# A change to a kernel

A Trainium2 kernel in raw Bass. Each change is traced through the code before it is run; then its result is given, and at the end why.

## The inputs

From the reference program:

~~~python
kernel_name = 'mk_adaln_d1_jaxref_r4_6dfda8'
~~~

The reference program's inputs, by name, type and shape:

~~~text
L0_attn_x: float32 [2, 2048, 256]
L0_attn_W_qkv: float32 [768, 256]
L0_attn_b_qkv: float32 [768]
L0_attn_W_out: float32 [256, 256]
L0_attn_b_out: float32 [256]
L0_ffn_W1: float32 [256, 1024]
L0_ffn_b1: float32 [1024]
L0_ffn_A1: float32 [3, 256, 8]
L0_ffn_B1: float32 [3, 8, 1024]
L0_ffn_R1: float32 [256, 3]
L0_ffn_W2: float32 [1024, 256]
L0_ffn_b2: float32 [256]
L0_ffn_A2: float32 [3, 1024, 8]
L0_ffn_B2: float32 [3, 8, 256]
L0_ffn_R2: float32 [1024, 3]
L0_c: float32 [2, 256]
L0_wmod: float32 [256, 1536]
~~~

## The kernel

This version passes the check below. Parts that the changes do not touch are left out, as marked.

~~~python
from contextlib import ExitStack
import concourse.bass as bass
from concourse import mybir
P = 128
F32 = mybir.dt.float32
F32R = mybir.dt.float32r
BF16 = mybir.dt.bfloat16
ALU = mybir.AluOpType
ACT = mybir.ActivationFunctionType
AX = mybir.AxisListType.X
B, S, D = 2, 2048, 256
NH, HD = 16, 16
FF = 1024
E, R = 3, 8
ER = E * R
ZC = ER + E
ZP = ZC + 1
LR = 96
KC, FC = D // P, FF // P
T = B * S
BLK = 512
TT = BLK // P
NBLK = T // BLK
# ... lines 24 to 27 left out
HG = NH // GH
NG = B * HG
NJ = S // BLK
STACK = 64
MROWS = 2
ROWS = STACK - MROWS
UNITS = [(g, J) for g in range(NG) for J in (range(NJ) if g % 2 == 0 else range(NJ - 1, -1, -1))]
NU = len(UNITS)
STEPS = [(u, t) for u, (g, J) in enumerate(UNITS) for t in range(4 * (J + 1))]
NS = len(STEPS)
FIRST = {u: min(n for n in range(NS) if STEPS[n][0] == u) for u in range(NU)}
LAST = {u: max(n for n in range(NS) if STEPS[n][0] == u) for u in range(NU)}
LAST_OF_G = {g: max(LAST[u] for u in range(NU) if UNITS[u][0] == g) for g in range(NG)}
# ... lines 41 to 45 left out
def diagonal(n):
    u, t = STEPS[n]
    return t >= 4 * UNITS[u][1]
def max_events():
    tiles = []
    for u, (g, J) in enumerate(UNITS):
        mine = [(u, r, (p,), cb, BLK, False) for r in range(4) for p in range(2) for cb in range(J)]
        for r in range(4):
            mine += [(u, r, ps, J, (r + 1) * P, True) for ps in (((0, 1),) if r < 2 else ((0,), (1,)))]
        tiles += [("max",) + m for m in mine]
    ends = {max(i for i, m in enumerate(tiles) if m[1] == u): u for u in range(NU)}
    events = []
    for i, m in enumerate(tiles):
        events.append(m)
        for lag, kind in ((4, "turn"), (3, "low"), (2, "high"), (1, "neg")):
            if i - lag in ends:
                events.append((kind, ends[i - lag]))
    for lag in range(1, 5):
        for k, kind in ((1, "neg"), (2, "high"), (3, "low"), (4, "turn")):
# ... lines 65 to 83 stand in the diff
def blocks_of(g):
# ... lines 85 to 99 stand in the diff
    return FIRST_LOAD[g] + PARTS * (max(blocks_of(g).index(j) for j in range(J + 1)) + 1) + 2
def slots():
    ready = [0]
    for e in range(NF):
        ready.append(ready[-1] + fill_work(e))
    at = [0]
    for n in range(NS):
        at.append(at[-1] + step_work(n))
    ends = {u: max(1, FIRST[u] - LEAD) for u in range(1, NU)}
    done = TURN_FILL[0] + 1 + 4
    out = [range(0, done)]
    for n in range(NS):
        pace = max([0] + [(ready[TURN_FILL[u] + 1] - ready[done]) / (at[ends[u]] - at[n])
                          for u in range(1, NU) if ends[u] > n])
        upto, first = ready[done] + pace * step_work(n), done
        while done < NF and ready[done + 1] <= upto + fill_work(done) / 2 and loaded_before(done) <= n:
            done += 1
        if n + 1 == NS:
# ... lines 118 to 125 stand in the diff
STORE_R = {g: min(NS, LAST_OF_G[g] + PV_LAG + 10) for g in range(NG)}
BLOCKS = [J for J in range(NJ)] + [NJ + J for J in range(NJ - 1, -1, -1)]
W_PIECES = 8
W_STEP, W_FROM = 6, 10
CLEARS = 16
def until(eng, sem, count):
    if count > 0:
        eng.wait_ge(sem, count)
def build_program(nc, x, cT, wmod, wqkvT, bqkv, bv, woutT, bout, w1, b1, ar1, bl1, w2, b2, ar2, bl2, out):
    qk_parts = nc.dram_tensor("qk_parts", [2, 2, D, T], F32, kind="Internal").ap()
    o_all = nc.dram_tensor("o_all", [B, HG, P, S], F32, kind="Internal").ap()
    rden_rows = nc.dram_tensor("rden_rows", [B, NJ, NH, BLK], F32, kind="Internal").ap()
    with ExitStack() as whole:
        def sem(name):
            return whole.enter_context(nc.semaphore(name))
        ps = whole.enter_context(nc.psum_tensor("ps", [P, 8, BLK], F32))
        base = (nc.sbuf_base + 31) // 32 * 32
        class Region:
            def __init__(self, start):
                self.at = start
            def __call__(self, name, shape, dt=F32):
                size = 2 if dt == BF16 else 4
                for n in shape[1:]:
                    size *= n
                t = nc.alloc_sbuf_tensor_at(name, shape, dt, offset=self.at)
                self.at += (size + 31) // 32 * 32
                return t
            def pair(self, name, shape):
                return tuple(self(f"{name}_{h}", shape, F32R) for h in ("hi", "lo"))
        keep = Region(base)
        wout_p = keep.pair("wout", [P, KC, D])
        ar1_p = keep.pair("ar1", [P, KC, ZP])
        bl1_s = keep("bl1_s", [LR, FF], F32R)
        bl2_s = keep("bl2_s", [LR, D], F32R)
        b1_sb = keep("b1_sb", [P, FC])
        gates = keep("gates", [P, 2, B, D])
# ... lines 162 to 164 left out
        ident = keep("ident", [P, P])
# ... lines 166 to 182 left out
        kst, qst = [stacks("kst0", [P, 2, S], F32R)], [stacks("qst0", [P, 2, S], F32R)]
# ... lines 184 to 204 left out
        parts = a("parts", [P, 2, 2, 2 * KC, BLK], F32R)
# ... lines 206 to 210 left out
        w1_p = w.pair("w1", [P, KC, FF])
        w2_p = w.pair("w2", [P, FC, D + ZP])
# ... lines 213 to 251 stand in the diff
        c_in, wmod_in, wqkv_in, bias_in = sem("c_in"), sem("wmod_in"), sem("wqkv_in"), sem("bias_in")
        small_in, pad_in, x_in = sem("small_in"), sem("pad_in"), [sem(f"x_in{q}") for q in range(2)]
        consts, tables, padded, exp_c, silu_done = sem("consts"), sem("tables"), sem("padded"), sem("exp_c"), sem("silu_done")
        setup, w_hi, w_lo = sem("setup"), sem("w_hi"), sem("w_lo")
        small_hi, small_lo = sem("small_hi"), sem("small_lo")
# ... lines 257 to 266 left out
        fill_done, max_red, neg_done, m_high, m_low = (
            sem("fill_done"), sem("max_red"), sem("neg_done"), sem("m_high"), sem("m_low"))
        m_in = [sem(f"m_in{q}") for q in range(2)]
        st_done, exp_done, pv_done, o_out = (
            sem("st_done"), sem("exp_done"), sem("pv_done"), sem("o_out"))
        o_stored = [sem(f"o_stored{q}") for q in range(2)]
        rden_done = sem("rden_done")
        rden_stored = [sem(f"rden_stored{q}") for q in range(2)]
# ... lines 275 to 281 stand in the diff
        (zg_set, o_norm, o_hi, o_lo, p_done, xbias_done, x1_done, x1b_done, var2, std2, xhat2_done, xT2,
         h2_out, h2_lo, z1_done, z1_sub, z1_exp, zg1_done, zg1_turned, zg1_copied, f1_done, f1_out, hid_lo_done,
# ... lines 284 to 290 left out
        T_BANK, V_BANK, QK_BANK, COL_BANK = 0, 2, 4, 7
        S_BANK, L_BANK, L_BUFS, O_BANK = 0, 4, 3, 7
        H_BANK, Y_BANK = 2, 4
# ... lines 294 to 310 left out
        def product(pe, out, lhs, rhs, chunks, start=True, stop=True):
            for k in range(chunks):
                for n, (i, j) in enumerate(PASSES):
                    last = pe.matmul(out, lhs(i, k), rhs(j, k), start=(start and k == 0 and n == 0),
                                     stop=(stop and k == chunks - 1 and n == len(PASSES) - 1))
            return last
# ... lines 317 to 340 left out
        with nc.Block() as block:
            @block.sync
            def _(sp):
# ... lines 344 to 412 left out
                def load_w(k):
                    until(sp, ffn_lo, 2 * k)
                    cols = slice(k % (W_PIECES // KC) * (KC * FF // W_PIECES), (k % (W_PIECES // KC) + 1) * (KC * FF // W_PIECES))
                    r0 = k // (W_PIECES // KC) * P
                    sp.dma_start(w1_in[:], w1[r0:r0 + P, cols]).then_inc(w_in, 16)
                    sp.dma_start(w2_in[:, 0:D], w2[k * P:(k + 1) * P, :]).then_inc(w_in, 16)
                    sp.dma_start(w2_in[:, D:D + ZC], ar2[k * P:(k + 1) * P, :]).then_inc(w_in, 16)
# ... lines 420 to 430 stand in the diff
                    sp.dma_start(xs2[:, q], xb_in[n]).then_inc(x2_in[q], 16)
                for n in range(NS):
# ... lines 433 to 460 left out
                for g in range(NG):
                    if STORE_R[g] == NS:
                        store_rden(g)
# ... lines 464 to 473 stand in the diff
                        load(i + 3)
# ... lines 475 to 477 left out
            def _(pool):
# ... lines 479 to 574 left out
                for n in range(NS):
                    if n % W_STEP == 5 and 0 <= n // W_STEP - W_FROM < W_PIECES:
                        split_w(n // W_STEP - W_FROM)
                    for g in range(NG - 2):
                        if n == LAST_OF_G[g] + PV_LAG + 2:
# ... lines 580 to 586 stand in the diff
                    pool.tensor_tensor(xs2[:, q], xs2[:, q], boutg[:, b:b + 1, :].broadcast_to((P, TT, D)),
                                       ALU.add).then_inc(xbias_done, 1)
# ... lines 589 to 592 left out
                def base_y(i):
                    q = i % 2
                    pool.wait_ge(y_gated, i + 1)
                    pool.wait_ge(x1b_done, i + 1)
# ... lines 597 to 607 stand in the diff
                pool.tensor_tensor(hT2[0][1][:], hf2[:], hT2[0][0][:].bitcast(F32), ALU.subtract).then_inc(h2_lo, 1)
# ... lines 609 to 618 left out
            def _(pe):
# ... lines 620 to 681 left out
                def mask_queries(bank, col):
                    for half in range(2):
                        for par in range(2):
                            rows = slice(par * STACK, (par + 1) * STACK)
# ... lines 686 to 688 left out
                def mask_keys(heads):
                    for half in range(2):
                        for n, h in heads:
                            rows = slice(h % 2 * STACK, (h % 2 + 1) * STACK)
                            last = pe.matmul(ps[:, L_BANK + (4 * n + h) % L_BUFS, 0:P], eye_h[rows, half, :],
# ... lines 694 to 709 stand in the diff
                                     ident[:]).then_inc(fill_done, 1)
                        return
# ... lines 712 to 731 stand in the diff
                        for par in range(2):
# ... lines 733 to 744 stand in the diff
                        g, J = UNITS[u]
# ... lines 746 to 749 left out
                        rows = slice(h % 2 * STACK, h % 2 * STACK + ROWS + MROWS)
# ... lines 751 to 758 left out
                def values(n, part=None):
# ... lines 760 to 776 left out
                    if part != 0:
                        last.then_inc(pv_done, 1)
                pe.wait_ge(h_out, NBLK * 2 * KC)
# ... lines 780 to 823 stand in the diff
                    pe.wait_ge(xhat2_done, i + 1)
                    for k in range(KC):
                        for t in range(TT):
                            last = pe.transpose(ps[:, T_BANK + k, t * P:(t + 1) * P],
# ... lines 828 to 852 stand in the diff
                    for e, (u, v, m) in enumerate(order):
                        if t == 0 and (u, v) != (0, 1):
# ... lines 855 to 862 stand in the diff
                    pe.wait_ge(zg2_copied, i + 1)
                    pe.wait_ge(y_gated, i + 1)
                    for t in range(TT):
# ... lines 866 to 882 stand in the diff
                            turn_gated(1, i - 1, zg2_done, zg2_turned)
# ... lines 884 to 901 left out
            def _(act):
# ... lines 903 to 942 left out
                def copy_out(u):
                    act.wait_ge(pv_done, LAST[u] + 1)
                    until(act, o_stored[u % 2], 16 * O_DMAS * (u // 2))
                    act.copy(o_sb[:, u % 2, :], ps[:, O_BANK, :]).then_inc(o_out, 1)
# ... lines 947 to 956 stand in the diff
                        i = 4 * n + h
                        act.wait_ge(st_done, i + 1)
                        act.activation(prob[:, n % P_BUFS, h, 0:width], ps[:, L_BANK + i % L_BUFS, 0:width],
# ... lines 960 to 970 stand in the diff
                        act.wait_ge(xT2, (i - 1) * KC + k + 1)
                        until(act, h2_lo, i)
# ... lines 973 to 1005 stand in the diff
                        if m == 5 and i + 1 < NBLK:
# ... lines 1007 to 1014 stand in the diff
                ready = Links(dve, setup)
# ... lines 1016 to 1019 left out
                def rescale(n):
# ... lines 1021 to 1089 left out
                def negative(u):
                    J = UNITS[u][1]
# ... lines 1092 to 1107 left out
                def invert(g):
                    for q in range(2):
                        dve.wait_ge(o_stored[q], 16 * O_DMAS * NJ // 2 * (g + 1))
# ... lines 1111 to 1119 stand in the diff
                                             gates[:, 0, b:b + 1, :].broadcast_to((P, TT, D)), ALU.mult)
                def add_x(i):
# ... lines 1122 to 1140 left out
                def front_modulate(e):
                    b = BLOCKS[0] // NJ
                    dve.wait_ge(fill_done, e + 1)
                    for k in range(KC):
                        last = dve.tensor_scalar(hf2[:, k, :], ps[:, S_BANK + 2 * (e % 2) + k, :],
                                                 mod[:, b, 2, k:k + 1], mod[:, b, 3, k:k + 1], ALU.mult, ALU.add)
# ... lines 1147 to 1152 stand in the diff
                        while INVERT[done] < SLOT_OF[FILL_OF[i]] - 1:
# ... lines 1154 to 1166 left out
                    if ev[0] == "rescale":
# ... lines 1168 to 1211 stand in the diff
                    dve.wait_ge(z2_done, i + 1)
# ... lines 1213 to 1216 left out
                def result(i):
# ... lines 1218 to 1222 left out
                    dve.tensor_tensor(y[:, q], y[:, q], y_low[:], ALU.add).then_inc(y_done, 1)
                attention_over(dve)
# ... lines 1225 to 1237 stand in the diff
                    if back:
                        result(i - 1)
# ... lines 1240 to 1255 left out
def kernel(**inputs):
# ... lines 1257 to 1272 left out
    for name in _NAMES:
        arr = np.ascontiguousarray(laid[name])
        arrays[f"in_{name}"] = arr
        args.append(nc.dram_tensor(f"in_{name}", arr.shape, mybir.dt.from_np(arr.dtype), kind="ExternalInput").ap())
# ... lines 1277 to 1280 left out
~~~

## The check

Each version is built for the chip and then run in the instruction-level simulator with its race detector on. The run must end, and the outputs must be finite and agree with the reference within bounds. A version can fail by a data race, a semaphore race, a deadlock, NaN or inf, wrong values, a read of memory that it has not written, or a refusal by the build. The simulator fills memory that was never written with NaN and refuses most reads of bytes that still belong to an earlier tile.

## Change 1, to the kernel above

~~~diff
--- before.py
+++ after.py
@@ -65,19 +65,14 @@
             if k >= lag and len(tiles) - 1 + lag - k in ends:
                 events.append((kind, ends[len(tiles) - 1 + lag - k]))
     return events
-def with_front(events):
-    def tile(u, k):
-        return [i for i, ev in enumerate(events) if ev[:2] == ("max", u)][k]
-    at = {tile(NU - 3, 17): ("project", 0), tile(NU - 2, 6): ("rescale", 0), tile(NU - 1, 0): ("turn_x", 0)}
-    return [x for i, ev in enumerate(events) for x in ([at[i]] if i in at else []) + [ev]]
-EVENTS = with_front(max_events())
-FILLS = [i for i, ev in enumerate(EVENTS) if ev[0] in ("max", "turn", "project", "turn_x")]
-FILL_OF = {i: e for e, i in enumerate(FILLS)}
+EARLY_H = 4
+FRONT = [(285, ("project", 0)), (290, ("rescale", 0)), (292, ("turn_x", 0)), (295, ("route", 0)), (297, ("weigh", 0)),
+         (299, ("gates", 0))] + [(302 + 4 * m, ("hidden", m)) for m in range(EARLY_H)]
+FRONT_FILLS = ("project", "turn_x", "route", "gates", "hidden")
+EVENTS = max_events()
+FILLS = [i for i, ev in enumerate(EVENTS) if ev[0] in ("max", "turn")]
 NF = len(FILLS)
-LAST_FILL = {u: max(e for e, i in enumerate(FILLS) if EVENTS[i][:2] == ("max", u)) for u in range(NU)}
 TURN_FILL = {u: next(e for e, i in enumerate(FILLS) if EVENTS[i] == ("turn", u)) for u in range(NU)}
-TURN_X_FILL = next(e for e, i in enumerate(FILLS) if EVENTS[i][0] == "turn_x")
-LOAD_FRONT, ROOT_FRONT = LAST_OF_G[NG - 3] + 22, FIRST[NU - 4] + 14
 LEAD = 3
 PART_DMAS, PARTS = 3, 4
 FIRST_LOAD = {1: 2} | {g: LAST_OF_G[g - 2] + 1 for g in range(2, NG)}
@@ -85,15 +80,11 @@
     return [J for h, J in UNITS if h == g]
 def fill_work(e):
     ev = EVENTS[FILLS[e]]
-    if ev[0] in ("project", "turn_x"):
-        return 4000 if ev[0] == "project" else 1100
     return 300 if ev[0] == "turn" else 2 * len(ev[3]) * ev[5] + 60
 def step_work(n):
     return BLK - skip_of(n) + 512
 def loaded_before(e):
     ev = EVENTS[FILLS[e]]
-    if ev[0] in ("project", "turn_x"):
-        return LAST_OF_G[NG - 2] + 4
     g, J = UNITS[ev[1]]
     if ev[0] == "turn" or g < 1:
         return 0
@@ -118,8 +109,35 @@
             done = NF
         out.append(range(first, done))
     return out
-ORDER = slots()
+def with_front(order):
+    slot_of = {FILLS[e]: s for s, es in enumerate(order) for e in es}
+    events, slots, todo = [], [], list(FRONT)
+    for i, ev in enumerate(EVENTS):
+        while i in slot_of and todo and todo[0][0] + 1 < slot_of[i]:
+            slots.append(todo[0][0] + 1)
+            events.append(todo.pop(0)[1])
+        slots.append(slot_of[i] if i in slot_of else None)
+        events.append(ev)
+    for n, ev in todo:
+        slots.append(n + 1)
+        events.append(ev)
+    return events, slots
+EVENTS, slots_of_events = with_front(slots())
+FILLS = [i for i, ev in enumerate(EVENTS) if ev[0] in ("max", "turn") + FRONT_FILLS]
+FILL_OF = {i: e for e, i in enumerate(FILLS)}
+NF = len(FILLS)
+ORDER = [[e for e, i in enumerate(FILLS) if slots_of_events[i] == s] for s in range(NS + 1)]
 SLOT_OF = {e: s for s, es in enumerate(ORDER) for e in es}
+LAST_FILL = {u: max(e for e, i in enumerate(FILLS) if EVENTS[i][:2] == ("max", u)) for u in range(NU)}
+TURN_FILL = {u: next(e for e, i in enumerate(FILLS) if EVENTS[i] == ("turn", u)) for u in range(NU)}
+FRONT_FILL = {EVENTS[i]: e for e, i in enumerate(FILLS) if EVENTS[i][0] in FRONT_FILLS}
+TURN_X_FILL = FRONT_FILL["turn_x", 0]
+LOAD_FRONT = LAST_OF_G[NG - 3] + 22
+ROOT_FRONT, GATE_FRONT = SLOT_OF[FRONT_FILL["project", 0]] + 3, SLOT_OF[FRONT_FILL["route", 0]] + 1
+HIDDEN_STEP = {SLOT_OF[FRONT_FILL["hidden", m]]: m for m in range(EARLY_H)}
+def pieces_of(es):
+    parts = {"project": TT, "route": TT, "turn_x": KC, "hidden": KC}
+    return [(e, k) for e in es for k in range(parts.get(EVENTS[FILLS[e]][0], 1))]
 STORE_M = {u: SLOT_OF[TURN_FILL[u]] for u in range(NU)}
 STORE_O = {u: min(NS, LAST[u] + PV_LAG + 2) for u in range(NU)}
 INVERT = {g: min(NS, LAST_OF_G[g] + PV_LAG + 8) for g in range(NG)}
@@ -213,39 +231,63 @@
         bufs_at = w.at
         kst.append(w("kst1", [P, 2, S], F32R))
         qst.append(w("qst1", [P, 2, S], F32R))
+        vw_at = w.at
         vw = w("vw", [P, 2, S // P, GH, 2 * HD])
         prob = w("prob", [P, P_BUFS, GH, BLK])
         o_sb = w("o_sb", [P, 2, BLK])
+        w_in_at = w.at
         w1_in = w("w1_in", [P, KC * FF // W_PIECES])
         w2_in = w("w2_in", [P, D + ZP])
         assert w.at <= nc.sbuf_usable_end, w.at
         room = Region(rest_at)("room", [P, 4, 2 * B * D])
         f = Region(v_at)
         xs2 = f("xs2", [P, 2, TT, D])
-        o_raw = f("o_raw", [P, 2, KC, BLK])
-        rd = f("rd", [P, 2, KC, BLK])
+        o_raw_at = f.at
+        o_raw = [f(f"o_raw{q}", [P, KC, BLK]) for q in range(2)]
+        rd_at = f.at
+        rd = [f(f"rd{q}", [P, KC, BLK]) for q in range(2)]
         oT = f.pair("oT", [P, KC, BLK])
         x1 = f("x1", [P, 2, TT, D])
         x1b = f("x1b", [P, 2, TT, D])
+        xhat2_at = f.at
         xhat2 = f("xhat2", [P, TT, D])
+        hf2_at = f.at
         hf2 = f("hf2", [P, KC, BLK])
         hT2 = [f.pair("hT2_0", [P, KC, BLK])]
         assert f.at <= rest_at
         f = Region(bufs_at)
         HRING = 4
         hidf = f("hidf", [P, HRING, BLK])
-        hid = f.pair("hid", [P, FC, BLK])
+        hid = [f("hid_hi", [P, FC, BLK], F32R)]
+        y_low = f("y_low", [P, TT, D])
+        zgT1 = f("zgT1", [LR, 2, BLK], F32R)
+        assert f.at == vw_at
+        y = f("y", [P, 2, TT, D])
+        hid.append(f("hid_lo", [P, FC, BLK], F32R))
         gmax = f("gmax", [P, TT])
         gexp = f("gexp", [P, TT, E])
         gsum = f("gsum", [P, TT])
         zf = f("zf", [P, TT, ER])
         zg = f("zg", [P, 2, TT, LR])
-        zgT1 = f("zgT1", [LR, 2, BLK], F32R)
         zgT2 = f("zgT2", [LR, BLK], F32R)
         hT2.append(f.pair("hT2_1", [P, KC, BLK]))
-        y_low = f("y_low", [P, TT, D])
-        y = f("y", [P, 2, TT, D])
         assert f.at <= nc.sbuf_usable_end, f.at
+        over = Region(vw_at)
+        hid_front = [over.pair(f"hid_{m}", [P, BLK]) for m in range(2)]
+        for m, at in ((2, o_raw_at), (3, rd_at)):
+            hid_front.append(Region(at).pair(f"hid_{m}", [P, BLK]))
+        zg_front = Region(xhat2_at)("zg_front", [P, TT, LR])
+        hidf_front = Region(hf2_at)("hidf_front", [P, KC, BLK])
+        over = Region(w_in_at)
+        zgT_front = over("zgT_front", [LR, BLK], F32R)
+        z_front = over("z_front", [P, TT, 32])
+        zf_front = over("zf_front", [P, TT, ER])
+        gexp_front = over("gexp_front", [P, TT, E])
+        gmax_front = over("gmax_front", [P, TT])
+        gsum_front = over("gsum_front", [P, TT])
+        assert over.at <= nc.sbuf_usable_end
+        def hid_at(i, m, h):
+            return hid_front[m][h][:] if i == 0 and m < EARLY_H else hid[h][:, m, :]
         xb_in = x.rearrange("(n t p) d -> n p t d", t=TT, p=P)
         out_b = out.rearrange("(n t p) d -> n p t d", t=TT, p=P)
         o_feat = o_all.rearrange("c g (h v r) t -> c v (g h) r t", v=2, r=HD)
@@ -275,7 +317,8 @@
         vw_set, v_wide = sem("vw_set"), sem("v_wide")
         w_in = sem("w_in")
         ffn_hi, ffn_lo, bound = sem("ffn_hi"), sem("ffn_lo"), sem("bound")
-        front_hi = sem("front_hi")
+        front_hi, front_sub, front_exp, front_zg, front_out = (
+            sem("front_hi"), sem("front_sub"), sem("front_exp"), sem("front_zg"), sem("front_out"))
         o_in = [sem(f"o_in{q}") for q in range(2)]
         x2_in = [sem(f"x2_in{q}") for q in range(2)]
         y_stored = [sem(f"y_stored{q}") for q in range(2)]
@@ -420,11 +463,13 @@
                 def load(i):
                     n, q = BLOCKS[i], i % 2
                     until(sp, o_lo, i - 1)
+                    if i == 2:
+                        sp.wait_ge(z2_done, 1)
                     for k in range(KC):
-                        sp.dma_start(o_raw[:, q, k, :],
+                        sp.dma_start(o_raw[q][:, k, :],
                                      o_feat[n // NJ, 0, k * 8:(k + 1) * 8, :,
                                             n % NJ * BLK:(n % NJ + 1) * BLK]).then_inc(o_in[q], 16)
-                        sp.dma_start(rd[:, q, k, :],
+                        sp.dma_start(rd[q][:, k, :],
                                      rden_rows[n // NJ, n % NJ, k * 8:(k + 1) * 8, :].unsqueeze(1)
                                      .broadcast_to((8, HD, BLK))).then_inc(o_in[q], 16)
                     until(sp, x1_done, i - 1)
@@ -464,10 +509,10 @@
                 def store(i):
                     sp.wait_ge(y_done, i + 1)
                     sp.dma_start(out_b[BLOCKS[i]], y[:, i % 2]).then_inc(y_stored[i % 2], 16)
-                load(2)
                 for q in range(2):
                     sp.wait_ge(o_stored[q], 16 * O_DMAS * NU // 2)
                     sp.wait_ge(rden_stored[q], 16 * NG // 2)
+                load(2)
                 for i in range(NBLK):
                     store(i)
                     if i + 3 < NBLK:
@@ -580,7 +625,7 @@
                             widen(g + 2)
                 def normalise_o(i):
                     pool.wait_ge(o_in[i % 2], (i // 2 + 1) * 16 * 2 * KC)
-                    pool.tensor_tensor(o_raw[:, i % 2], o_raw[:, i % 2], rd[:, i % 2], ALU.mult).then_inc(o_norm, 1)
+                    pool.tensor_tensor(o_raw[i % 2][:], o_raw[i % 2][:], rd[i % 2][:], ALU.mult).then_inc(o_norm, 1)
                 def biases(i):
                     q, b = i % 2, BLOCKS[i] // NJ
                     pool.wait_ge(x2_in[q], (i // 2 + 1) * 16)
@@ -597,11 +642,16 @@
                     pool.tensor_tensor(y[:, q], y[:, q], x1b[:, q], ALU.add).then_inc(y_based, 1)
                 normalise_o(0)
                 pool.wait_ge(o_norm, 1)
-                pool.tensor_copy(oT[0][:], o_raw[:, 0]).then_inc(o_hi, 1)
+                pool.tensor_copy(oT[0][:], o_raw[0][:]).then_inc(o_hi, 1)
                 pool.wait_ge(o_hi, 1)
-                pool.tensor_tensor(oT[1][:], o_raw[:, 0], oT[0][:].bitcast(F32), ALU.subtract).then_inc(o_lo, 1)
+                pool.tensor_tensor(oT[1][:], o_raw[0][:], oT[0][:].bitcast(F32), ALU.subtract).then_inc(o_lo, 1)
                 biases(0)
                 normalise_o(1)
+                pool.wait_ge(o_norm, 2)
+                pool.wait_ge(fill_done, FRONT_FILL["project", 0] + 1)
+                pool.tensor_copy(oT[0][:], o_raw[1][:]).then_inc(o_hi, 1)
+                pool.wait_ge(o_hi, 2)
+                pool.tensor_tensor(oT[1][:], o_raw[1][:], oT[0][:].bitcast(F32), ALU.subtract).then_inc(o_lo, 1)
                 pool.wait_ge(max_red, TURN_X_FILL + 1)
                 pool.tensor_copy(hT2[0][0][:], hf2[:]).then_inc(front_hi, 1)
                 pool.wait_ge(front_hi, 1)
@@ -694,16 +744,17 @@
                                              mask_kh[rows, half, :], start=False, stop=True, skip_group_check=True)
                             if half == 1:
                                 last.then_inc(st_done, 1)
-                def output(bank):
-                    for t in range(TT):
+                def output(bank, ts=range(TT)):
+                    for t in ts:
                         last = product(pe, ps[:, bank + t // 2, t % 2 * D:(t % 2 + 1) * D],
                                        lambda i, k: oT[i][:, k, t * P:(t + 1) * P],
                                        lambda i, k: wout_p[i][:, k, :], KC)
                     return last
-                def fill(e):
+                def fill(e, k):
                     ev = EVENTS[FILLS[e]]
                     bank = S_BANK + 2 * (e % 2)
-                    until(pe, max_red, e - 1)
+                    if k == 0:
+                        until(pe, max_red, e - 1)
                     if ev[0] == "turn":
                         pe.wait_ge(m_low, ev[1] + 1)
                         pe.transpose(ps[:, bank, 0:P], mparts[:].bitcast(F32),
@@ -712,20 +763,44 @@
                     if ev[0] == "project":
                         pe.wait_ge(o_lo, 1)
                         pe.wait_ge(small_lo, 4)
-                        output(bank).then_inc(fill_done, 1)
+                        last = output(bank, (k,))
+                        if k == TT - 1:
+                            last.then_inc(fill_done, 1)
                         return
                     if ev[0] == "turn_x":
                         pe.wait_ge(xhat2_done, 1)
-                        for k in range(KC):
-                            for t in range(TT):
-                                last = pe.transpose(ps[:, bank + k, t * P:(t + 1) * P],
-                                                    xhat2[:, t, k * P:(k + 1) * P], ident[:])
+                        for t in range(TT):
+                            last = pe.transpose(ps[:, bank + k, t * P:(t + 1) * P],
+                                                xhat2[:, t, k * P:(k + 1) * P], ident[:])
+                        if k == KC - 1:
+                            last.then_inc(fill_done, 1)
+                        return
+                    if ev[0] == "route":
+                        pe.wait_ge(h2_lo, 1)
+                        last = routed(0, bank, k)
+                        if k == TT - 1:
+                            last.then_inc(fill_done, 1)
+                        return
+                    if ev[0] == "gates":
+                        pe.wait_ge(front_zg, 1)
+                        for t in range(TT):
+                            last = pe.transpose(ps[0:LR, bank, t * P:(t + 1) * P], zg_front[:, t, :], ident[:])
                         last.then_inc(fill_done, 1)
+                        return
+                    if ev[0] == "hidden":
+                        m = ev[1]
+                        pe.wait_ge(max_red, FRONT_FILL["gates", 0] + 1)
+                        pe.wait_ge(ffn_lo, 2 * W_PIECES)
+                        product(pe, ps[:, bank, :], lambda v, c: w1_p[v][:, k, m * P:(m + 1) * P],
+                                lambda v, c: hT2[0][v][:, k, :], 1, start=(k == 0), stop=False)
+                        if k == KC - 1:
+                            pe.matmul(ps[:, bank, :], bl1_s[:, m * P:(m + 1) * P], zgT_front[:],
+                                      start=False, stop=True).then_inc(fill_done, 1)
                         return
                     _, u, r, pairs, cb, width, on_diagonal = ev
                     g, J = UNITS[u]
-                    q, k = qst[g % 2], kst[g % 2]
-                    if e == 0 or EVENTS[FILLS[e - 1]][0] == "turn" or EVENTS[FILLS[e - 1]][1] != u:
+                    q, keys = qst[g % 2], kst[g % 2]
+                    if e == 0 or EVENTS[FILLS[e - 1]][0] != "max" or EVENTS[FILLS[e - 1]][1] != u:
                         for j in range(J + 1):
                             pe.wait_ge(kq_in[g % 2][j], 16 * K_DMAS * (g // 2 + 1))
                     for at, p in enumerate(pairs):
@@ -733,12 +808,22 @@
                             rows = slice(par * STACK, par * STACK + ROWS)
                             last = pe.matmul(ps[:, bank + par, at * width:(at + 1) * width],
                                              q[rows, p, J * BLK + r * P:J * BLK + (r + 1) * P],
-                                             k[rows, p, cb * BLK:cb * BLK + width],
+                                             keys[rows, p, cb * BLK:cb * BLK + width],
                                              start=(at == 0), stop=True, skip_group_check=(at > 0))
                     if on_diagonal:
                         for at in range(len(pairs)):
                             last = mask_queries(bank, (at + 1) * width - P)
                     last.then_inc(fill_done, 1)
+                def routed(i, bank, t):
+                    return product(pe, ps[:, bank, t * 32:t * 32 + ZP],
+                                   lambda v, k: hT2[i % 2][v][:, k, t * P:(t + 1) * P],
+                                   lambda v, k: ar1_p[v][:, k, :], KC)
+                def hidden_front(m):
+                    pe.wait_ge(max_red, NF)
+                    product(pe, ps[:, H_BANK + m % 2, :], lambda v, k: w1_p[v][:, k, m * P:(m + 1) * P],
+                            lambda v, k: hT2[0][v][:, k, :], KC, stop=False)
+                    pe.matmul(ps[:, H_BANK + m % 2, :], bl1_s[:, m * P:(m + 1) * P], zgT_front[:],
+                              start=False, stop=True).then_inc(f1_done, 1)
                 def logits(*heads):
                     for n, h in heads:
                         u, t = STEPS[n]
@@ -780,44 +865,49 @@
                 pe.wait_ge(v_out, NBLK)
                 pe.wait_ge(tables, 12)
                 for e in ORDER[0]:
-                    fill(e)
+                    fill(e, 0)
                 pe.wait_ge(qk_lo, NBLK * 2 * KC)
                 for n in range(0, NS, 2):
-                    es = [*ORDER[1 + n], *ORDER[2 + n]]
+                    each = [pieces_of(ORDER[1 + n]), pieces_of(ORDER[2 + n])]
+                    both = each[0] + each[1]
                     u = STEPS[n][0]
-                    if not diagonal(n) and n > FIRST[u] and len(es) <= 4:
+                    if not diagonal(n) and n > FIRST[u] and len(both) <= 4:
                         logits((n, 0), (n, 1))
-                        for e in es[0:1]:
-                            fill(e)
+                        for piece in both[0:1]:
+                            fill(*piece)
                         logits((n, 2))
                         values(n - 2, 0)
                         logits((n, 3), (n + 1, 0))
-                        for e in es[1:2]:
-                            fill(e)
+                        for piece in both[1:2]:
+                            fill(*piece)
                         values(n - 2, 1)
                         logits((n + 1, 1))
-                        for e in es[2:3]:
-                            fill(e)
+                        for piece in both[2:3]:
+                            fill(*piece)
                         logits((n + 1, 2), (n + 1, 3))
                         values(n - 1)
-                        for e in es[3:]:
-                            fill(e)
+                        for piece in both[3:]:
+                            fill(*piece)
                     else:
                         for m in (n, n + 1):
+                            mine = each[m - n]
+                            cut = 1 if m + 1 in HIDDEN_STEP else 2
                             if m >= PV_LAG:
                                 values(m - PV_LAG)
                             logits((m, 0), (m, 1))
-                            for e in ORDER[1 + m][:2]:
-                                fill(e)
+                            for piece in mine[:cut]:
+                                fill(*piece)
                             logits((m, 2), (m, 3))
-                            for e in ORDER[1 + m][2:]:
-                                fill(e)
+                            for piece in mine[cut:]:
+                                fill(*piece)
+                hidden_front(EARLY_H)
                 values(NS - 2)
+                hidden_front(EARLY_H + 1)
                 values(NS - 1)
                 def project_out(i):
                     pe.wait_ge(o_hi, i + 1)
                     pe.wait_ge(o_lo, i + 1)
-                    until(pe, zg1_copied, i)
+                    until(pe, zg1_copied, i - 1)
                     until(pe, zg2_copied, i - 1)
                     output(T_BANK).then_inc(p_done, 1)
                 def turn_x(i):
@@ -828,25 +918,24 @@
                                                 xhat2[:, t, k * P:(k + 1) * P], ident[:])
                         last.then_inc(xT2, 1)
                 def route_in(i):
-                    until(pe, h2_out, i * 2 * KC)
+                    pe.wait_ge(h2_out, i * 2 * KC)
                     pe.wait_ge(h2_lo, i + 1)
                     for t in range(TT):
-                        last = product(pe, ps[:, T_BANK, t * 32:t * 32 + ZP],
-                                       lambda v, k: hT2[i % 2][v][:, k, t * P:(t + 1) * P],
-                                       lambda v, k: ar1_p[v][:, k, :], KC)
+                        last = routed(i, T_BANK, t)
                     last.then_inc(z1_done, 1)
                 def turn_gated(v, i, ready, turned):
-                    pe.wait_ge(ready, i + 1)
+                    pe.wait_ge(ready, i + v)
                     for t in range(TT):
                         last = pe.transpose(ps[0:LR, T_BANK + 1 - v, t * P:(t + 1) * P], zg[:, v, t, :],
                                             ident[:])
                     last.then_inc(turned, 1)
                 def hidden(i, m):
-                    until(pe, f1_out, i * 2 * FC + 2 * (m - 1) if m >= 2 else i * 2 * FC)
+                    pe.wait_ge(f1_out, i * 2 * FC + 2 * (m - 1) if m >= 2 else i * 2 * FC)
                     product(pe, ps[:, H_BANK + m % 2, :], lambda v, k: w1_p[v][:, k, m * P:(m + 1) * P],
                             lambda v, k: hT2[i % 2][v][:, k, :], KC, stop=False)
                 def hidden_low_rank(i, m):
-                    pe.matmul(ps[:, H_BANK + m % 2, :], bl1_s[:, m * P:(m + 1) * P], zgT1[:, i % 2, :],
+                    gated = zgT_front[:] if i == 0 else zgT1[:, i % 2, :]
+                    pe.matmul(ps[:, H_BANK + m % 2, :], bl1_s[:, m * P:(m + 1) * P], gated,
                               start=False, stop=True).then_inc(f1_done, 1)
                 def down(i, t):
                     order = [(0, v, m) for m in range(FC) for v in range(2)] + [(1, 0, m) for m in range(FC)]
@@ -855,8 +944,8 @@
                             if u == 0:
                                 pe.wait_ge(f1_out, i * 2 * FC + 2 * (m + 1))
                             else:
-                                pe.wait_ge(hid_lo_done, i * FC + m + 1)
-                        last = pe.matmul(ps[:, Y_BANK + t, 0:D + ZP], hid[u][:, m, t * P:(t + 1) * P],
+                                until(pe, hid_lo_done, i * FC + m + 1 - EARLY_H)
+                        last = pe.matmul(ps[:, Y_BANK + t, 0:D + ZP], hid_at(i, m, u)[:, t * P:(t + 1) * P],
                                          w2_p[v][:, m, :], start=(e == 0), stop=(e == len(order) - 1))
                     return last
                 def down_low_rank(i):
@@ -866,17 +955,19 @@
                         last = pe.matmul(ps[:, Y_BANK + t, 0:D], zgT2[:, t * P:(t + 1) * P], bl2_s[:],
                                          start=True, stop=True)
                     last.then_inc(y_psum, 1)
-                pe.wait_ge(small_lo, 4)
-                pe.wait_ge(ffn_lo, 2 * W_PIECES)
-                route_in(0)
+                project_out(1)
+                for m in range(EARLY_H + 2, FC):
+                    hidden(0, m)
+                    hidden_low_rank(0, m)
                 for i in range(NBLK):
-                    hidden(i, 0)
-                    turn_gated(0, i, zg1_done, zg1_turned)
-                    hidden(i, 1)
-                    pe.wait_ge(zg1_copied, i + 1)
-                    hidden_low_rank(i, 0)
-                    hidden_low_rank(i, 1)
-                    for m in range(2, FC):
+                    if i >= 1:
+                        hidden(i, 0)
+                        turn_gated(0, i, zg1_done, zg1_turned)
+                        hidden(i, 1)
+                        pe.wait_ge(zg1_copied, i)
+                        hidden_low_rank(i, 0)
+                        hidden_low_rank(i, 1)
+                    for m in range(2, FC if i >= 1 else 0):
                         hidden(i, m)
                         hidden_low_rank(i, m)
                         if m == 2 and i >= 1:
@@ -947,10 +1038,24 @@
                 def root2(i):
                     act.wait_ge(var2, i + 1)
                     act.activation(rstd2[:], mv2[:, :, 1], ACT.Sqrt, bias=eps[:]).then_inc(std2, 1)
+                def early_hidden_out(m, part):
+                    e = FRONT_FILL["hidden", m]
+                    act.wait_ge(fill_done, e + 1)
+                    if part == 0:
+                        if m >= 2:
+                            act.wait_ge(max_red, FRONT_FILL["hidden", m - 2] + 1)
+                        if m == 0:
+                            act.wait_ge(pv_done, LAST_OF_G[NG - 2] + 1)
+                    dst = hidf_front[:, m % 2, :] if part == 0 else hid_at(0, m, 0)
+                    act.activation(dst, ps[:, S_BANK + 2 * (e % 2), :], ACT.Relu,
+                                   bias=b1_sb[:, m:m + 1]).then_inc(f1_out, 1)
                 first_stage_over(act)
                 for n in range(NS):
                     if n == ROOT_FRONT:
                         root2(0)
+                    if n == GATE_FRONT:
+                        act.wait_ge(front_sub, 1)
+                        act.activation(gexp_front[:], gexp_front[:], ACT.Exp).then_inc(front_exp, 1)
                     width = BLK - skip_of(n)
                     until(act, pv_done, n - P_BUFS + 1)
                     for h in range(GH):
@@ -960,11 +1065,13 @@
                                        ACT.Exp).then_inc(exp_done, 1)
                         if h == 1 and n - PV_LAG in UNIT_AT_END:
                             copy_out(UNIT_AT_END[n - PV_LAG])
+                        if n in HIDDEN_STEP and h % 2 == 1:
+                            early_hidden_out(HIDDEN_STEP[n], h // 2)
                 copy_out(NU - 1)
                 def o_high(i):
                     act.wait_ge(o_norm, i + 1)
                     until(act, p_done, i - 1)
-                    act.copy(oT[0][:], o_raw[:, i % 2]).then_inc(o_hi, 1)
+                    act.copy(oT[0][:], o_raw[i % 2][:]).then_inc(o_hi, 1)
                 def modulate2(i):
                     b = BLOCKS[i] // NJ
                     for k in range(KC):
@@ -973,33 +1080,33 @@
                         for dst in (hf2[:, k, :], hT2[i % 2][0][:, k, :]):
                             act.activation(dst, ps[:, T_BANK + k, :], ACT.Identity, bias=mod[:, b, 3, k:k + 1],
                                            scale=mod[:, b, 2, k:k + 1]).then_inc(h2_out, 1)
-                def exponentials(i, sub, exp_done):
-                    act.wait_ge(sub, i + 1)
+                def exponentials(i, sub, exp_done, count):
+                    act.wait_ge(sub, i + count)
                     act.activation(gexp[:], gexp[:], ACT.Exp).then_inc(exp_done, 1)
                 def gated_in(i):
-                    act.wait_ge(zg1_turned, i + 1)
+                    act.wait_ge(zg1_turned, i)
                     act.copy(zgT1[:, i % 2, :], ps[0:LR, T_BANK + 1, :]).then_inc(zg1_copied, 1)
                 def gated_down(i):
                     act.wait_ge(zg2_turned, i + 1)
                     until(act, y_psum, i)
                     act.copy(zgT2[:], ps[0:LR, T_BANK, :]).then_inc(zg2_copied, 1)
                 def hidden_out(i, m):
-                    act.wait_ge(f1_done, i * FC + m + 1)
+                    act.wait_ge(f1_done, i * FC + m + 1 - EARLY_H)
                     if m == 0:
                         until(act, z2_done, i)
-                    until(act, hid_lo_done, i * FC + m - HRING + 1 if m >= HRING else i * FC)
-                    for dst in (hidf[:, m % HRING, :], hid[0][:, m, :]):
+                    until(act, hid_lo_done, (i * FC + m - HRING + 1 if m >= HRING else i * FC) - EARLY_H)
+                    for dst in (hidf[:, m % HRING, :], hid_at(i, m, 0)):
                         act.activation(dst, ps[:, H_BANK + m % 2, :], ACT.Relu,
                                        bias=b1_sb[:, m:m + 1]).then_inc(f1_out, 1)
                 attention_over(act)
-                exponentials(0, z1_sub, z1_exp)
                 for i in range(NBLK):
                     if i >= 1:
-                        exponentials(i - 1, z2_sub, z2_exp)
-                    if i + 1 < NBLK:
+                        exponentials(i - 1, z2_sub, z2_exp, 1)
+                    if 1 <= i < NBLK - 1:
                         o_high(i + 1)
-                    gated_in(i)
-                    for m in range(FC):
+                    if i >= 1:
+                        gated_in(i)
+                    for m in range(0 if i >= 1 else EARLY_H, FC):
                         hidden_out(i, m)
                         if m == 2 and i >= 1:
                             gated_down(i - 1)
@@ -1007,8 +1114,8 @@
                             root2(i + 1)
                     if i + 1 < NBLK:
                         modulate2(i + 1)
-                        exponentials(i + 1, z1_sub, z1_exp)
-                exponentials(NBLK - 1, z2_sub, z2_exp)
+                        exponentials(i + 1, z1_sub, z1_exp, 0)
+                exponentials(NBLK - 1, z2_sub, z2_exp, 1)
                 gated_down(NBLK - 1)
             @block.vector
             def _(dve):
@@ -1111,9 +1218,21 @@
                     until(dve, rden_stored[g % 2], 16 * (g // 2))
                     dve.reciprocal(rden[:, g % 2, :], den[:, g % 2, :]).then_inc(rden_done, 1)
                 link = Links(dve, dve3)
+                def weighed(z, gexp, gsum, zf, zg):
+                    link(dve.tensor_reduce(gsum[:], gexp[:], AX, ALU.add))
+                    link(dve.reciprocal(gsum[:], gsum[:]))
+                    link(dve.scalar_tensor_tensor(out=gexp[:], in0=gexp[:], scalar=1.0 / R,
+                                                  in1=gsum[:].unsqueeze(2).broadcast_to((P, TT, E)),
+                                                  op0=ALU.mult, op1=ALU.mult))
+                    link(dve.tensor_tensor(zf[:].rearrange("p t (e r) -> p t e r", r=R),
+                                           z[:, :, 0:ER].rearrange("p t (e r) -> p t e r", r=R),
+                                           gexp[:].unsqueeze(3).broadcast_to((P, TT, E, R)), ALU.mult))
+                    link(dve.tensor_copy(zg[:, :, 0:ER].bitcast(F32R), zf[:]), wait=False)
+                    link(dve.tensor_copy(zg[:, :, 32:32 + ER].bitcast(F32R), zf[:]))
+                    return dve.tensor_tensor(zg[:, :, 64:64 + ER].bitcast(F32R), zf[:], zg[:, :, 0:ER], ALU.subtract)
                 def low_o(i):
                     dve.wait_ge(o_hi, i + 1)
-                    dve.tensor_tensor(oT[1][:], o_raw[:, i % 2], oT[0][:].bitcast(F32), ALU.subtract).then_inc(o_lo, 1)
+                    dve.tensor_tensor(oT[1][:], o_raw[i % 2][:], oT[0][:].bitcast(F32), ALU.subtract).then_inc(o_lo, 1)
                 def gated(i, bank):
                     q, b = i % 2, BLOCKS[i] // NJ
                     return dve.tensor_tensor(x1[:, q], ps[:, bank:bank + 2, :].rearrange("p a (t d) -> p (a t) d", t=2),
@@ -1147,6 +1266,28 @@
                         if k < KC - 1:
                             link(last, wait=False)
                     last.then_inc(max_red, 1)
+                def front_route(e):
+                    dve.wait_ge(fill_done, e + 1)
+                    dve.wait_ge(ffn_lo, 2 * W_PIECES)
+                    dve.tensor_copy(z_front[:], ps[:, S_BANK + 2 * (e % 2), 0:TT * 32].rearrange(
+                        "p (t c) -> p t c", c=32)).then_inc(max_red, 1)
+                    dve.wait_ge(max_red, e + 1)
+                    lv = z_front[:, :, ER:ZC]
+                    link(dve.tensor_reduce(gmax_front[:], lv, AX, ALU.max))
+                    dve.tensor_tensor(gexp_front[:], lv, gmax_front[:].unsqueeze(2).broadcast_to((P, TT, E)),
+                                      ALU.subtract).then_inc(front_sub, 1)
+                def front_weigh():
+                    dve.wait_ge(fill_done, TURN_X_FILL + 1)
+                    link(dve.memset(zg_front[:], 0.0))
+                    dve.wait_ge(front_exp, 1)
+                    weighed(z_front, gexp_front, gsum_front, zf_front, zg_front[:]).then_inc(front_zg, 1)
+                def front_gates(e):
+                    dve.wait_ge(fill_done, e + 1)
+                    dve.tensor_copy(zgT_front[:], ps[0:LR, S_BANK + 2 * (e % 2), :]).then_inc(max_red, 1)
+                def front_hidden(e, m):
+                    dve.wait_ge(f1_out, 2 * m + 2)
+                    dve.tensor_tensor(hid_at(0, m, 1), hidf_front[:, m % 2, :], hid_at(0, m, 0).bitcast(F32),
+                                      ALU.subtract).then_inc(max_red, 1)
                 done = 0
                 for i, ev in enumerate(EVENTS):
                     if ev[0] == "max":
@@ -1168,44 +1309,42 @@
                         standardise_x1(0)
                     if ev[0] == "turn_x":
                         front_modulate(FILL_OF[i])
+                    if ev[0] == "route":
+                        front_route(FILL_OF[i])
+                    if ev[0] == "weigh":
+                        front_weigh()
+                    if ev[0] == "gates":
+                        front_gates(FILL_OF[i])
+                    if ev[0] == "hidden":
+                        front_hidden(FILL_OF[i], ev[1])
                 for g in range(done, NG):
                     invert(g)
                 def low2(i):
                     dve.wait_ge(h2_out, i * 2 * KC)
                     dve.tensor_tensor(hT2[i % 2][1][:], hf2[:], hT2[i % 2][0][:].bitcast(F32),
                                       ALU.subtract).then_inc(h2_lo, 1)
-                def route(v, z, i, done, sub, exp_done, zg_done):
+                def route(v, z, i, done, sub, exp_done, zg_done, count):
                     lv = z[:, :, ER:ZC]
-                    dve.wait_ge(done, i + 1)
+                    dve.wait_ge(done, i + count)
                     link(dve.tensor_reduce(gmax[:], lv, AX, ALU.max))
                     dve.tensor_tensor(gexp[:], lv, gmax[:].unsqueeze(2).broadcast_to((P, TT, E)),
                                       ALU.subtract).then_inc(sub, 1)
-                    dve.wait_ge(exp_done, i + 1)
-                    link(dve.tensor_reduce(gsum[:], gexp[:], AX, ALU.add))
-                    link(dve.reciprocal(gsum[:], gsum[:]))
-                    link(dve.scalar_tensor_tensor(out=gexp[:], in0=gexp[:], scalar=1.0 / R,
-                                                  in1=gsum[:].unsqueeze(2).broadcast_to((P, TT, E)),
-                                                  op0=ALU.mult, op1=ALU.mult))
-                    link(dve.tensor_tensor(zf[:].rearrange("p t (e r) -> p t e r", r=R),
-                                           z[:, :, 0:ER].rearrange("p t (e r) -> p t e r", r=R),
-                                           gexp[:].unsqueeze(3).broadcast_to((P, TT, E, R)), ALU.mult))
-                    highs = [zg[:, v, :, r0:r0 + ER].bitcast(F32R) for r0 in (0, 32)]
-                    for hi in highs:
-                        link(dve.tensor_copy(hi, zf[:]), wait=(hi is highs[1]))
-                    dve.tensor_tensor(zg[:, v, :, 64:64 + ER].bitcast(F32R), zf[:], zg[:, v, :, 0:ER],
-                                      ALU.subtract).then_inc(zg_done, 1)
+                    dve.wait_ge(exp_done, i + count)
+                    weighed(z, gexp, gsum, zf, zg[:, v]).then_inc(zg_done, 1)
                 def route_in(i):
-                    until(dve, zg1_turned, i)
+                    until(dve, zg1_turned, i - 1)
                     route(0, ps[:, T_BANK, 0:TT * 32].rearrange("p (t c) -> p t c", c=32), i,
-                          z1_done, z1_sub, z1_exp, zg1_done)
+                          z1_done, z1_sub, z1_exp, zg1_done, 0)
                 def route_hidden(i):
                     until(dve, zg2_turned, i)
-                    route(1, ps[:, Y_BANK:Y_BANK + TT, D:D + ZP], i, z2_done, z2_sub, z2_exp, zg2_done)
+                    route(1, ps[:, Y_BANK:Y_BANK + TT, D:D + ZP], i, z2_done, z2_sub, z2_exp, zg2_done, 1)
                 def hid_low(i, m):
+                    if i == 0 and m < EARLY_H:
+                        return
                     dve.wait_ge(f1_out, i * 2 * FC + 2 * m + 2)
                     if m == 0:
                         until(dve, z2_done, i)
-                    dve.tensor_tensor(hid[1][:, m, :], hidf[:, m % HRING, :], hid[0][:, m, :].bitcast(F32),
+                    dve.tensor_tensor(hid_at(i, m, 1), hidf[:, m % HRING, :], hid_at(i, m, 0).bitcast(F32),
                                       ALU.subtract).then_inc(hid_lo_done, 1)
                 def gate_y(i):
                     q, b = i % 2, BLOCKS[i] // NJ
@@ -1225,13 +1364,12 @@
                 dve.wait_ge(bound, 11)
                 dve.memset(zg[:], 0.0).then_inc(zg_set, 1)
                 dve.wait_ge(zg_set, 1)
-                route_in(0)
                 for i in range(NBLK):
                     front, back = i + 1 < NBLK, i >= 1
                     if back:
                         route_hidden(i - 1)
                         gate_y(i - 1)
-                    if front:
+                    if front and back:
                         low_o(i + 1)
                     for m in range(4):
                         hid_low(i, m)
~~~

### Trace

1. Hunks in diff order.
 - `with_front` now runs on the slot order: front events are project 285, rescale 290, turn_x 292, route 295, weigh 297, gates 299 and hidden 302/306/310/314.
 - Fill tables are rebuilt; `ROOT_FRONT`, `GATE_FRONT`, `HIDDEN_STEP` and `pieces_of` are new or changed.
 - SBUF: `o_raw` and `rd` are split, `hid`, `y`, `y_low` and `zgT1` move. New overlays are `hid_front`, `zg_front`, `hidf_front` and those at `w_in_at`.
 - Four semaphores are added.
 - SP: `load(2)` moves and waits for `z2_done`.
 - Pool: block 1's `oT` split moves there.
 - PE: fills run in pieces, with new fills in banks 0-3, then `hidden_front`, an early `project_out(1)` and shifted counts.
 - ACT: `early_hidden_out` and the gate exponential are added.
 - DVE: `weighed` and four front handlers are added.

2. Sizes. `o_all` has P = 128 = GH*2*HD rows, so GH = 4, HG = 4, NG = 8, 40 steps per g and NS = 320. `assert f.at == vw_at`: hidf 8192 + hid_hi 16384 + y_low 4096 + zgT1 4096 = 32768. kst1 + qst1 = 2*16384 = 32768. The assert holds.

3. Do the `w_in_at` overlays meet the tail's buffers? From vw_at: y 8192, hid_lo 16384, gmax/gexp/gsum 128, zf 384, zg 3072, zgT2 2048, hT2_1 8192, ending at 38400. vw 16384 + o_sb 4096 + prob at 8192 per slot. The paired branch issues `logits((n + 1, 3))` before `values(n - 1)`, while ACT needs `pv_done >= n + 2 - P_BUFS` at step n+1. That cannot run with two slots, so P_BUFS >= 3 and w_in_at is at least 45056. They are disjoint, and `zgT_front` survives until `hidden_low_rank(0, 7)`. The overlays' end has its own assert, against a limit that cannot be formed here; they use 3072 bytes against the 2176 of the staging pair. Staging reads are over by DVE's `ffn_lo` wait.

4. Is vw still read when hid_0 and hid_1 are written? They take 2*4096 = 8192 bytes, exactly vw slot 0, last used by g = 6. ACT waits `pv_done >= LAST_OF_G[6] + 1 = 280` at m = 0. Closed. y[:, 0:2] covers the same 8192 bytes, and DVE passes `route_hidden(0)` (z2_done 1, after `down(0)`) before `gate_y(0)`; Pool's `base_y` waits for y_gated.

5. hid_2 covers o_raw[0], hid_3 covers rd[0], 4096 bytes each. Their Pool reads end at o_lo 1, which precedes the project fill and so every hidden fill. `load(2)` refills them only after `z2_done`, when the down product has read them. The later `load(3)` into o_raw[1] needs o_lo 2, now raised by Pool after its reads.

6. zg_front covers xhat2: DVE waits for the turn_x fill before the memset, and for the gates fill (PE's read) before any later x1 standardisation on the same engine. hidf_front covers hf2: the route fill waits `h2_lo`, so Pool's read is over. Slots m%2 are reused at m = 2, 3 behind max_red of hidden m-2. `modulate2(1)` rewrites hf2 after xT2, from PE's `turn_x(1)`, which follows `max_red >= NF`. Closed.

7. Can PE wait for a hidden drain that waits for later logits? Fill e+2 needs max_red e+1, and ACT finishes hidden fill e in the next step after h = 3. Two fills at the front of step 303 would therefore lock. The slots need hand work. Midpoint rule, 13428 units of work left at step 293 (turn 29 done), due at 305:
 - 293-296: one off-diagonal fill each, leaving 9092.
 - 297: two (572, 1084), leaving 7436.
 - 298-301: one each (828, 828, 1084, 1084), leaving 3612.
 - 302: target 2408, midpoints 3326 and 2498, so two, leaving 1956.
 - 303: target 978, midpoint 1542 passes and 714 does not, so one fill.
 - 304: 828 and the turn.
 This takes `skip_of` as 128 per diagonal step, which is a left-out line.

8. Step 302 then has [r0, r1, h0, h1] and step 303 has one fill, e+1, needing only max_red e. Fill e+2 comes in step 304, after all logits of 303. Later: 2468 units due at 313 put single fills at steps 309, 311 and 312. Hidden 1 sits at 306, hidden 2 at 310 and hidden 3 at 314; none is followed by two fills in the next step. No lock.

9. ACT's other stalls: step 289 waits for var2 of the project fill of step 285. Step 297 waits for front_sub, from the route fill of step 295, which needs Pool's h2_lo after turn_x at 292. Each producer was issued earlier. `weigh` needs only ACT's start of step 297.

10. PSUM. Each fill raises max_red once, in fill order, so `until(pe, max_red, e - 1)` at k = 0 protects bank 2*(e%2) for e-2. For hidden, DVE raises it after `f1_out >= 2m+2`, so after both ACT reads. The hidden group starts at k = 0 only and closes with bl1; logits between pieces use banks 4-6. `front_route` copies 128 columns of which route wrote 28 in each 32. The rest hold older products of the bank; PSUM data stay when bits are cleared, by the Trainium skill's PSUM page, and columns 28-31 are never used.

11. Counts. f1_out: 4*2 early + 4*2 late = 16 = 2*FC. f1_done and hid_lo_done are 4 short: `hidden_out(0,4)` waits f1_done 1, and block 1 m = 0 waits hid_lo_done 4. `hidden(0,6)` waits f1_out 10, given by m = 4. z1 and zg1 counts start at block 1: PE waits zg1_done i, ACT zg1_turned i, DVE z1_done i. o_hi is 1, 2 from Pool, 3 from ACT, and p_done 1 comes from `project_out(1)`. All agree.

12. Does `down(0)` overwrite bank 7 or 4 early, now that f1_out 2 is met early? PE first passes `hidden(0, 6)`, needing f1_out 10, which ACT gives after `copy_out(NU - 1)`. Closed. The zg memset over prob follows `invert(7)`, which waits for all o_stored. hid_hi over kst1 is written after ACT's last exponential.

13. Does `load(2)` after z2_done lock Pool? `normalise_o(2)` now waits for `down(0)`; if it came before `biases(1)` and PE turned x of block 1 before `down(0)`, it would. The Pool loop is left out; its prologue order is `biases(0)`, `normalise_o(1)`, which would carry on as `biases(1)`, `normalise_o(2)`. No printed line shows a cycle.

14. Nothing printed fails. The riskiest accesses are the hid_front writes into vw slot 0 and o_raw[0], closed by `act.wait_ge(pv_done, LAST_OF_G[NG - 2] + 1)` and `sp.wait_ge(z2_done, 1)`. The residual risk is a deadlock from the unseen Pool loop or a slot count. A pass is forecast.

Verdict before the run: it passes the check (chance of passing: 80 in 100).

### Result

The version passed the check. It also gave the right result on a Trainium2 chip.

## Why change 1 passed

A near version failed with a data race:

~~~text
RaceCondition: Single-core race (core 0)
WRITE(hid_lo_129) without proper synchronization with prior op READ(hid_0_hi_141) which is PE instruction #6762, but this WRITE is only synchronized with PE instructions through #6746.
Prior Instruction I-11025 :  PE Matmult out=[dt.float32@ps_set+2048:[[4096, 128], [1, 284]]] in=[dt.float32r@w2_lo_105_set:[[2272, 128], [1, 284]], dt.float32r@hid_0_hi_141_set:[[512, 128], [1, 128]]] start_tensor_calc=False stop_tensor_calc=False tile_size=(128, 128) tile_position=(0, 0) 
[cut]
~~~

From that version to this one:

~~~diff
--- before.py
+++ after.py
@@ -259,5 +259,10 @@
         HRING = 4
         hidf = f("hidf", [P, HRING, BLK])
-        hid = f.pair("hid", [P, FC, BLK])
+        hid = [f("hid_hi", [P, FC, BLK], F32R)]
+        y_low = f("y_low", [P, TT, D])
+        zgT1 = f("zgT1", [LR, 2, BLK], F32R)
+        assert f.at == vw_at
+        y = f("y", [P, 2, TT, D])
+        hid.append(f("hid_lo", [P, FC, BLK], F32R))
         gmax = f("gmax", [P, TT])
         gexp = f("gexp", [P, TT, E])
@@ -265,9 +270,6 @@
         zf = f("zf", [P, TT, ER])
         zg = f("zg", [P, 2, TT, LR])
-        zgT1 = f("zgT1", [LR, 2, BLK], F32R)
         zgT2 = f("zgT2", [LR, BLK], F32R)
         hT2.append(f.pair("hT2_1", [P, KC, BLK]))
-        y_low = f("y_low", [P, TT, D])
-        y = f("y", [P, 2, TT, D])
         assert f.at <= nc.sbuf_usable_end, f.at
         over = Region(vw_at)
~~~

The easiest place to break is the overlay of the early hidden tiles on the tail's buffers. `hid_front[0]` and `hid_front[1]` take the 8192 bytes from `vw_at`, and `down(0)` reads them through `hid_at`.

In the near version `hid` was one pair behind `hidf`. `hid_lo` began at 8192 + 16384 = 24576 bytes past `bufs_at`, so its chunk m = 4 began at 32768, which is `vw_at` and the start of `hid_0_hi`. DVE's `hid_low(0, m)` waits only for `f1_out`, not for the down product. The message names that write, `hid_lo_129`, against a PE read of `hid_0_hi_141` with `w2_lo`. Its output at `ps` element 2048 is bank 4, `Y_BANK`, so it is `down(0, 0)`. That the write is chunk 4 is likely, from the layout.

Here `hid_lo` starts 8192 bytes past `vw_at`, and `y` takes the shared bytes. `assert f.at == vw_at` pins this. `gate_y(0)` follows `route_hidden(0)`, whose wait is `z2_done` 1, and `base_y` waits for `y_gated`.

The rule, from the message and the code: a write over bytes that another engine reads needs a wait that covers that read.

The trace in hindsight. Steps 3 and 4 decided it. Step 3 lays out "y 8192, hid_lo 16384" from `vw_at`, and step 4 closes `y` over the two early tiles by `z2_done`. Neither names `hid_lo` against `hid_front`, the pair of the near version, but their offsets keep it apart.

The recount gives 32768 bytes in step 2, 38400 and at least 45056 in step 3, 13428 and 2468 units in steps 7 and 8, and 16 for `f1_out` in step 11.

Step 7 assumed `skip_of`, and step 13 left the Pool loop open. The run ended, so neither doubt is a deadlock in this version.

To carry over. When early results are laid over a region that later buffers also cover, add up which later buffer lands on each early tile, and check that its first writer waits for the last reader of that tile, not merely for its own input.
